# A change to a kernel

A Trainium2 kernel in Tile for eight cores. Each change is traced through the code before it is run; then its result is given, and at the end why.

## The inputs

From the reference program:

~~~python
kernel_name = 'mk_seq_postln_d1_jaxref_r8_516b1a'
~~~

The reference program's inputs, by name, type and shape, before any split over the cores:

~~~text
L0_attn_X: bfloat16 [8, 512, 128]
L0_attn_W_in: bfloat16 [644, 128]
L0_attn_conv_w: bfloat16 [384, 4]
L0_attn_conv_b: bfloat16 [384]
L0_attn_dt_bias: bfloat16 [4]
L0_attn_A_log: bfloat16 [4]
L0_attn_D: bfloat16 [4]
L0_attn_norm_w: bfloat16 [256]
L0_attn_W_out: bfloat16 [128, 256]
L0_ffn_w_qkv: bfloat16 [128, 384]
L0_ffn_w_o: bfloat16 [128, 128]
L0_ffn_g1: bfloat16 [128]
L0_ffn_b1: bfloat16 [128]
L0_ffn_wg: bfloat16 [128, 8]
L0_ffn_w1: bfloat16 [8, 128, 512]
L0_ffn_bb1: bfloat16 [8, 512]
L0_ffn_w2: bfloat16 [8, 512, 128]
L0_ffn_bb2: bfloat16 [8, 128]
L0_ffn_g2: bfloat16 [128]
L0_ffn_b2: bfloat16 [128]
~~~

## The kernel

This version passes the check below.

~~~python
import concourse.bass as bass
import concourse.tile as tile
from concourse import mybir
from concourse.replica_groups import PhysicalAddress, get_dma_mask_from_physical, logical_to_physical_core_id
F32 = mybir.dt.float32
BF16 = mybir.dt.bfloat16
ACT = mybir.ActivationFunctionType
ALU = mybir.AluOpType
EPS = 1e-5
LIMIT = 60.0
LAG = 2
def input_shard_spec():
    return {"L0_attn_X": (("core_a", "core_b", "hbm"), None, None)}
def kernel(tc, ins, outs):
    nc = tc.nc
    pe, act, dve, pool = nc.tensor, nc.scalar, nc.vector, nc.gpsimd
    out = outs[0]
    I = lambda n: ins["L0_attn_" + n]
    J = lambda n: ins["L0_ffn_" + n]
    with tc.sbuf_pool(name="cst", bufs=1) as cp, tc.sbuf_pool(name="wrk", bufs=4) as wp, \
            tc.psum_pool(name="ps", bufs=1) as pp:
        every = [cp.tile([128, 8, (256, 128, 128)[q]], BF16, name=f"every{q}") for q in range(3)]
        with tc.collective(replica_groups=[list(range(8))], shared_outs=[t[:] for t in every], sems=6) as cc:
          with tc.block(name="main", schedule_with_timeline_sim=True):
              def psm(i, shape=(128, 512), dt=F32, name="m"):
                  return pp.tile(list(shape), dt, tag=f"m{i % 4}", bufs=1, name=name)
              def pss(dt=F32, name="s"):
                  return pp.tile([128, 2, 512], dt, tag="s", bufs=2, name=name)
              xq = cp.tile([128, 4, 128], BF16, name="xq")
              nc.sync.dma_start(out=xq[:], in_=I("X")[0, :, :].rearrange("(p n) d -> p n d", n=4))
              cw = cp.tile([128, 3, 4], BF16, name="cw")
              nc.scalar.dma_start(out=cw[:], in_=I("conv_w")[:, :].rearrange("(p n) k -> p n k", n=3))
              wdt = cp.tile([4, 128], BF16, name="wdt")
              nc.sync.dma_start(out=wdt[:], in_=I("W_in")[640:644, :])
              win = cp.tile([128, 3, 128], BF16, name="win")
              nc.scalar.dma_start(out=win[:], in_=I("W_in")[256:640, :].rearrange("(p n) d -> p n d", n=3))
              dtb = cp.tile([1, 4], BF16, name="dtb")
              nc.sync.dma_start(out=dtb[:], in_=I("dt_bias")[:].unsqueeze(0))
              alog = cp.tile([128, 4], BF16, name="alog")
              nc.scalar.dma_start(out=alog[:], in_=I("A_log")[:].partition_broadcast(128))
              wz = cp.tile([128, 2, 128], BF16, name="wz")
              nc.sync.dma_start(out=wz[:], in_=I("W_in")[0:256, :].rearrange("(p n) d -> p n d", n=2))
              cb = cp.tile([1, 384], BF16, name="cb")
              nc.scalar.dma_start(out=cb[:], in_=I("conv_b")[:].unsqueeze(0))
              xs = cp.tile([128, 4, 128], BF16, name="xs")
              nc.sync.dma_start(out=xs[:], in_=I("X")[0, :, :].rearrange("(n p) d -> p n d", p=128))
              dvec = cp.tile([128, 4], BF16, name="dvec")
              nc.sync.dma_start(out=dvec[:], in_=I("D")[:].partition_broadcast(128))
              nw = cp.tile([128, 2], BF16, name="nw")
              nc.sync.dma_start(out=nw[:], in_=I("norm_w")[:].rearrange("(n p) -> p n", p=128))
              wout = cp.tile([128, 256], BF16, name="wout")
              nc.sync.dma_start(out=wout[:], in_=I("W_out")[:, :])
              wqkv = cp.tile([128, 384], BF16, name="wqkv")
              nc.sync.dma_start(out=wqkv[:], in_=J("w_qkv")[:, :])
              wo = cp.tile([128, 128], BF16, name="wo")
              nc.sync.dma_start(out=wo[:], in_=J("w_o")[:, :])
              gb = {}
              for n in ("g1", "b1", "g2", "b2"):
                  gb[n] = cp.tile([128, 128], BF16, name=n)
                  nc.sync.dma_start(out=gb[n][:], in_=J(n)[:].partition_broadcast(128))
              wg = cp.tile([128, 8], BF16, name="wg")
              nc.sync.dma_start(out=wg[:], in_=J("wg")[:, :])
              bb1 = cp.tile([32, 128], BF16, name="bb1")
              nc.sync.dma_start(out=bb1[:], in_=J("bb1")[:, :].rearrange("e (c f) -> (e c) f", f=128))
              bb2 = cp.tile([128, 4, 128], BF16, name="bb2")
              pool.memset(bb2[:], 0.0)
              for i in range(4):
                  nc.sync.dma_start(out=bb2[32 * i:32 * i + 8, i, :], in_=J("bb2")[:, :])
              w1s = cp.tile([128, 8, 512], BF16, name="w1s")
              w2s = cp.tile([128, 8, 4, 128], BF16, name="w2s")
              for k in range(2):
                  nc.sync.dma_start(out=w1s[:, 4 * k:4 * k + 4, :],
                                    in_=J("w1")[4 * k:4 * k + 4, :, :].rearrange("e d f -> d e f"))
              for k in range(4):
                  nc.sync.dma_start(out=w2s[:, 2 * k:2 * k + 2, :, :].rearrange("f e c d -> f (e c) d"),
                                    in_=J("w2")[2 * k:2 * k + 2, :, :].rearrange("e (c f) d -> f (e c) d", f=128))
              def select(t, op, fill, pat, cm, base=0):
                  pool.affine_select(out=t, in_=t, compare_op=op, fill=fill, base=base,
                                     pattern=pat, channel_multiplier=cm)
              wu = cp.tile([128, 512], BF16, name="wu")
              dve.memset(wu[:], 0.0)
              ident = cp.tile([128, 128], BF16, name="ident")
              pool.memset(ident[:], 0.0)
              select(ident[:], ALU.not_equal, 1.0, [[-1, 128]], 1)
              xtp = cp.tile([128, 515], BF16, name="xtp")
              dve.memset(xtp[:, 0:3], 0.0)
              ones = cp.tile([1, 128], BF16, name="ones")
              dve.memset(ones[:], 1.0)
              mhalf = cp.tile([128, 1], F32, name="mhalf")
              dve.memset(mhalf[:], -0.5)
              epst = cp.tile([128, 1], F32, name="epst")
              dve.memset(epst[:], EPS)
              onesf = cp.tile([128, 128], F32, name="onesf")
              dve.memset(onesf[:], 1.0)
              Uf = cp.tile([128, 128], F32, name="Uf")
              pool.memset(Uf[:], 1.0)
              select(Uf[:], ALU.is_ge, 0.0, [[1, 128]], -1)
              Lf = cp.tile([128, 128], F32, name="Lf")
              pool.memset(Lf[:], 1.0)
              select(Lf[:], ALU.is_gt, 0.0, [[-1, 128]], 1)
              identz = cp.tile([128, 128], BF16, name="identz")
              pool.tensor_copy(identz[:], ident[:])
              pool.memset(identz[0:1, 0:1], 0.0)
              ident4 = cp.tile([128, 512], BF16, name="ident4")
              pool.tensor_copy(ident4[:].rearrange("p (h e) -> p h e", h=4), ident[:].unsqueeze(1).to_broadcast([128, 4, 128]))
              identf = cp.tile([128, 128], F32, name="identf")
              pool.tensor_copy(identf[:], ident[:])
              act.preload_act_table_set("natural_log_exp_and_others")
              pA = pss(name="pA")
              pB = pss(name="pB")
              def warm(n, w, r):
                  for k in range(n):
                      pe.matmul(pA[:, 0, 0:r.free_size()], lhsT=w, rhs=r, start=True, stop=True)
              warm(7, wu[:, 0:128], wu[:])
              lastexp, lastsel = [None], [None]
              xbc = cp.tile([128, 4, 384], BF16, name="xbc")
              zs = cp.tile([128, 4, 256], BF16, name="zs")
              def project(i):
                  pxz = pss(name="pxz")
                  xk = [xtp[:, 128 * i + k:128 * i + k + 128] for k in range(4)]
                  for k in range(4):
                      pe.matmul(pxz[:, 0, 0:384], lhsT=xk[k], rhs=wkt[:, k, :], start=(k == 0), stop=False)
                  pe.matmul(pxz[:, 0, 0:384], lhsT=ones[:, 0:128], rhs=cb[:], start=False, stop=True)
                  pe.matmul(pxz[:, 1, 0:256], lhsT=xk[3], rhs=wzt[:, 0:256], start=True, stop=True)
                  act.activation(xbc[:, i], pxz[:, 0, 0:384], ACT.Silu)
                  lastexp[0] = act.activation(zs[:, i], pxz[:, 1, 0:256], ACT.Silu)
                  return pxz
              px = psm(3, (128, 4, 128), BF16)
              for i in range(4):
                  pe.transpose(px[:, i, :], xq[:, i, :], ident[:])
              dve.tensor_copy(xtp[:, 3:515].rearrange("d (p n) -> d n p", n=4), px[:])
              wzt = cp.tile([128, 260], BF16, name="wzt")
              pz = pA[:, 1, 0:130].bitcast(BF16)
              pe.transpose(pz[:, 256:260], wdt[:], ident[0:4, 0:4])
              act.copy(wzt[:, 256:260], pz[:, 256:260])
              wkt = cp.tile([128, 4, 384], BF16, name="wkt")
              cwf = cp.tile([128, 3, 4], F32, name="cwf")
              dve.tensor_copy(cwf[:], cw[:])
              dg = [cp.tile([128, 4, 128], BF16, name=f"dg{c}") for c in range(3)]
              pk = []
              for c in range(3):
                  for k in range(4):
                      if k == 3:
                          act.activation(dg[c][:, k, :], ident[:], ACT.Copy, scale=cwf[:, c, k:k + 1])
                      else:
                          dve.tensor_scalar(dg[c][:, k, :], ident[:], cwf[:, c, k:k + 1], None, ALU.mult)
                  pk.append(psm(c, (128, 4, 128)))
                  pe.matmul(pk[c][:].rearrange("p a b -> p (a b)"), lhsT=win[:, c, :],
                            rhs=dg[c][:].rearrange("p a b -> p (a b)"), start=True, stop=True)
              pdt = pB[:, 0, 0:16]
              for i in range(4):
                  pe.matmul(pdt[:, 4 * i:4 * i + 4], lhsT=xtp[:, 3 + 128 * i:131 + 128 * i],
                            rhs=wzt[:, 256:260], start=True, stop=False)
                  pe.matmul(pdt[:, 4 * i:4 * i + 4], lhsT=ones[:, 0:128], rhs=dtb[:], start=False, stop=True)
              aexp = cp.tile([128, 4], F32, name="aexp")
              act.activation(aexp[:], alog[:], ACT.Exp)
              absv = cp.tile([128, 16], F32, name="absv")
              act.activation(absv[:], pdt, ACT.Abs)
              ev = cp.tile([128, 16], F32, name="ev")
              act.activation(ev[:], absv[:], ACT.Exp, scale=-1.0)
              lv = cp.tile([128, 16], F32, name="lv")
              act.activation(lv[:], ev[:], ACT.Ln, bias=1.0)
              dt = cp.tile([128, 16], F32, name="dt")
              dve.scalar_tensor_tensor(dt[:], in0=pdt, scalar=0.0, in1=lv[:], op0=ALU.max, op1=ALU.add)
              dA = cp.tile([128, 16], F32, name="dA")
              dve.scalar_tensor_tensor(dA[:].rearrange("p (i h) -> p i h", h=4),
                                       in0=dt[:].rearrange("p (i h) -> p i h", h=4), scalar=-1.0,
                                       in1=aexp[:].unsqueeze(1).to_broadcast([128, 4, 4]),
                                       op0=ALU.mult, op1=ALU.mult)
              af = cp.tile([128, 16], F32, name="af")
              act.activation(af[:], dA[:], ACT.Exp)
              p3 = pB[:, 1, 0:48]
              pe.matmul(p3[:, 0:16], lhsT=Uf[:], rhs=dA[:], start=True, stop=True)
              pe.matmul(p3[:, 16:32], lhsT=Lf[:], rhs=dA[:], start=True, stop=True)
              pe.matmul(p3[:, 32:48], lhsT=onesf[:], rhs=dA[:], start=True, stop=True)
              e3 = cp.tile([128, 48], F32, name="e3")
              dte = act.activation(e3[:], p3, ACT.Exp)
              for c in range(2):
                  pe.transpose(pz[:, c * 128:(c + 1) * 128], wz[:, c, :], ident[:])
              wk3 = wkt[:].rearrange("d k (p c) -> d c k p", c=3)
              dve.tensor_copy(wk3[:, 0], pk[0][:])
              act.copy(wk3[:, 1], pk[1][:])
              dve.tensor_copy(wk3[:, 2], pk[2][:])
              act.copy(wzt[:, 0:256].rearrange("d (p c) -> d c p", c=2), pz[:, 0:256].rearrange("d (c p) -> d c p", c=2))
              warm(4, ident[:], dg[0][:].rearrange("p a b -> p (a b)")[:, 0:256])
              warm(4, ident[:], xtp[:, 256:512])
              warm(3, ident[:], xtp[:, 0:256])
              with tc.issue_after(dte.ins):
                  act.preload_act_table_set("silu_and_others")
                  project(0)
              ah = cp.tile([128, 16], BF16, name="ah")
              dve.tensor_copy(ah[:], af[:])
              al = cp.tile([128, 16], BF16, name="al")
              started = dve.tensor_sub(al[:], af[:], ah[:])
              dtw = cp.tile([128, 16], F32, name="dtw")
              pool.tensor_mul(dtw[:], dt[:], e3[:, 16:32])
              ecum = e3[:, 0:16]
              etot = e3[:, 32:48]
              dD = cp.tile([128, 4, 128], BF16, name="dD")
              pool.tensor_mul(dD[:], ident[:].unsqueeze(1).to_broadcast([128, 4, 128]),
                              dvec[:].unsqueeze(2).to_broadcast([128, 4, 128]))
              NOSYNC = mybir.DependencyInfo(mybir.DependencyClass.NoSync, mybir.DependencyReason.DATA)
              def after(a, b):
                  tc.add_manual_dep(a.ins, b.ins.name, NOSYNC, reason="one PSUM bank")
              wot = cp.tile([128, 2, 128], BF16, name="wot")
              H = [None] * 4
              x1 = cp.tile([128, 4, 128], F32, name="x1")
              x1t = cp.tile([128, 512], BF16, name="x1t")
              x1b = cp.tile([128, 4, 128], BF16, name="x1b")
              xx2 = cp.tile([128, 4, 128], BF16, name="xx2")
              def stats(src):
                  st = wp.tile([128, 6], F32, name="st")
                  dve.bn_stats(st[:], src)
                  mv = wp.tile([128, 2], F32, name="mv")
                  dve.bn_aggr(mv[:], st[:])
                  rs = wp.tile([128, 1], F32, name="rs")
                  dve.tensor_scalar(rs[:], mv[:, 1:2], EPS, None, ALU.add)
                  pool.tensor_tensor(rs[:], rs[:], mhalf[:], ALU.pow)
                  return mv[:, 0:1], rs[:]
              def h4(ap):
                  return ap.rearrange("p (h e) -> p h e", h=4)
              def mamba_tile(i):
                  hs = slice(4 * i, 4 * i + 4)
                  tsl = slice(128 * i, 128 * i + 128)
                  if i > 0:
                      project(i)
                  yield
                  pab = psm(i, (128, 4, 128))
                  for h in range(4):
                      for n, t in enumerate((ah, al)):
                          pe.matmul(pab[:, h, :], lhsT=t[:, 4 * i + h:4 * i + h + 1].to_broadcast([128, 128]),
                                    rhs=identz[:], start=(n == 0), stop=(n == 1))
                  E = wp.tile([128, 512], BF16, name="E")
                  dve.tensor_tensor_scan(out=E[:], data0=pab[:].rearrange("p a b -> p (a b)"),
                                         data1=ident4[:], initial=0.0, op0=ALU.mult, op1=ALU.add)
                  yield
                  x_, z_ = xbc[:, i, 0:256], zs[:, i]
                  p2 = psm(i)
                  pbc = p2[0:64, 0:128].bitcast(BF16)
                  for c in range(2):
                      pe.transpose(pbc[:, 128 * c:128 * c + 128], xbc[:, i, 256 + 64 * c:320 + 64 * c], ident[:])
                  bc = wp.tile([64, 2, 128], BF16, name="bc")
                  act.copy(bc[:].rearrange("p a b -> p (a b)"), pbc)
                  pe.matmul(p2[:, 128:256], lhsT=bc[:, 0, :], rhs=bc[:, 1, :], start=True, stop=True)
                  gm = wp.tile([128, 128], BF16, name="gm")
                  act.copy(gm[:], p2[:, 128:256])
                  xdt = wp.tile([128, 256], BF16, name="xdt")
                  dve.tensor_mul(h4(xdt[:]), h4(x_), dt[:, hs].unsqueeze(2).to_broadcast([128, 4, 64]))
                  M = wp.tile([128, 4, 128], BF16, name="M")
                  dve.tensor_mul(M[:], E[:].rearrange("p (h e) -> p h e", h=4),
                                 gm[:].unsqueeze(1).to_broadcast([128, 4, 128]))
                  if i < 3:
                      xw = wp.tile([128, 256], BF16, name="xw")
                      pool.tensor_mul(h4(xw[:]), h4(x_), dtw[:, hs].unsqueeze(2).to_broadcast([128, 4, 64]))
                      pst = p2[0:64, 256:512]
                      pe.matmul(pst, lhsT=xbc[:, i, 256:320], rhs=xw[:], start=True, stop=True)
                      hb = cp.tile([64, 256], BF16, name=f"hb{i}")
                      if i == 0:
                          act.copy(hb[:], pst)
                      else:
                          ht = wp.tile([64, 256], F32, name="ht")
                          pool.tensor_mul(h4(ht[:]), h4(H[i - 1][:]),
                                          etot[0:64, hs].unsqueeze(2).to_broadcast([64, 4, 64]))
                          dve.tensor_add(hb[:], ht[:], pst)
                      H[i] = hb
                  if i > 0:
                      ez = wp.tile([128, 256], BF16, name="ez")
                      pool.tensor_mul(h4(ez[:]), h4(z_), ecum[:, hs].unsqueeze(2).to_broadcast([128, 4, 64]))
                  yield
                  py = psm(i)
                  if i > 0:
                      last = pe.matmul(py[:, 256:512], lhsT=bc[:, 1, :], rhs=H[i - 1][:], start=True, stop=True)
                  else:
                      last = None
                  for h in range(4):
                      e = slice(64 * h, 64 * h + 64)
                      a = pe.matmul(py[:, e], lhsT=dD[:, h, :], rhs=x_[:, e], start=True, stop=False)
                      b = pe.matmul(py[:, e], lhsT=M[:, h, :], rhs=xdt[:, e], start=False, stop=True)
                      if last is not None:
                          after(a, last)
                      after(b, a)
                      last = b
                  yg = wp.tile([128, 256], BF16, name="yg")
                  if i > 0:
                      y1 = wp.tile([128, 256], BF16, name="y1")
                      dve.tensor_mul(y1[:], py[:, 256:512], ez[:])
                      y2 = wp.tile([128, 256], BF16, name="y2")
                      dve.tensor_mul(y2[:], py[:, 0:256], z_)
                      dve.tensor_add(yg[:], y1[:], y2[:])
                  else:
                      dve.tensor_mul(yg[:], py[:, 0:256], z_)
                  sq = wp.tile([128, 256], BF16, name="sq")
                  ss = wp.tile([128, 1], F32, name="ss")
                  act.activation(sq[:], yg[:], ACT.Square, accum_out=ss[:])
                  rr = wp.tile([128, 1], F32, name="rr")
                  pool.tensor_scalar(rr[:], ss[:], 256.0 * EPS, None, ALU.add)
                  pool.tensor_tensor(rr[:], rr[:], mhalf[:], ALU.pow)
                  yield
                  p4 = psm(i)
                  pt = p4[:, 0:128].bitcast(BF16)
                  for c in range(2):
                      pe.transpose(pt[:, 128 * c:128 * c + 128], yg[:, c * 128:(c + 1) * 128], ident[:])
                  ygt = wp.tile([128, 2, 128], BF16, name="ygt")
                  act.copy(ygt[:].rearrange("p a b -> p (a b)"), pt)
                  po = p4[:, 128:256]
                  for c in range(2):
                      pe.matmul(po, lhsT=ygt[:, c, :], rhs=wot[:, c, :], start=(c == 0), stop=(c == 1))
                  r = wp.tile([128, 128], F32, name="r")
                  dve.scalar_tensor_tensor(r[:], in0=po, scalar=rr[:], in1=xx2[:, i, :], op0=ALU.mult, op1=ALU.add)
                  m, rs = stats(r[:])
                  dve.tensor_scalar(x1b[:, i, :], r[:], m, rs, ALU.subtract, ALU.mult)
                  pool.tensor_scalar(x1[:, i, :], r[:], m, rs, ALU.subtract, ALU.mult)
                  yield
                  ptx = p4[:, 256:320].bitcast(BF16)
                  pe.transpose(ptx, x1b[:, i, :], ident[:])
                  act.copy(x1t[:, tsl], ptx)
                  pq = psm(i, (128, 3, 128))
                  pe.matmul(pq[:, 0, :], lhsT=wqkv[:, 0:128], rhs=x1t[:, tsl], start=True, stop=True)
                  pe.matmul(pq[:, 1, :], lhsT=wqkv[:, 128:256], rhs=x1t[:, tsl], start=True, stop=True)
                  pe.matmul(pq[:, 2, :], lhsT=x1t[:, tsl], rhs=wqkv[:, 256:384], start=True, stop=True)
                  act.copy(qkt[:, :, tsl], pq[:, 0:2, :])
                  dve.tensor_mul(ktm[:, :, tsl], qkt[:, 1, tsl].unsqueeze(1).to_broadcast([128, 4, 128]), pm4[:])
                  dve.tensor_copy(va[:, i, :, 0:8], pq[:, 2, :].rearrange("p (h e) -> p h e", e=8))
                  yield
              va = cp.tile([128, 4, 16, 9], BF16, name="va")
              pool.memset(va[:], 1.0)
              cmask = cp.tile([128, 128], BF16, name="cmask")
              pool.tensor_copy(cmask[:], Uf[:])
              qkt = cp.tile([128, 2, 512], BF16, name="qkt")
              ktm = cp.tile([128, 4, 512], BF16, name="ktm")
              hT = cp.tile([128, 512], BF16, name="hT")
              wgf = cp.tile([128, 8], F32, name="wgf")
              wts = cp.tile([128, 4, 32], F32, name="wts")
              pool.memset(wts[:], 0.0)
              hx = cp.tile([128, 4, 128], F32, name="hx")
              t8 = cp.tile([128, 4, 8], F32, name="t8")
              lg = cp.tile([128, 4, 8], F32, name="lg")
              acc = cp.tile([128, 4, 128], F32, name="acc")
              x1b2 = cp.tile([128, 4, 128], F32, name="x1b2")
              def scores(i, m0, j0):
                  tsl = slice(128 * i, 128 * i + 128)
                  nb = i + 1
                  nm = 4 // nb
                  sc = pss()
                  for mi in range(nm):
                      for kb in range(nb):
                          for jj in range(2):
                              j = j0 + jj
                              c0 = (mi * nb + kb) * 128
                              pe.matmul(sc[:, jj, c0:c0 + 128],
                                        lhsT=ktm[32 * j:32 * j + 32, m0 + mi, 128 * kb:128 * kb + 128],
                                        rhs=qkt[32 * j:32 * j + 32, 0, tsl], start=True, stop=True)
                  n = nm * nb * 128
                  P = wp.tile([128, 2, 512], BF16, name="P", bufs=6)
                  lastexp[0] = act.activation(P[:, :, 0:n], sc[:, :, 0:n], ACT.Exp, scale=8.0 ** -0.5)
                  Pd = P[:, :, 0:n].rearrange("p j (m k q) -> p j m k q", m=nm, k=nb)[:, :, :, i, :]
                  if j0:
                      dve.tensor_mul(Pd, Pd, cmask[:].unsqueeze(1).unsqueeze(1).to_broadcast([128, 2, nm, 128]))
                  else:
                      lastsel[0] = pool.affine_select(out=Pd, in_=Pd, compare_op=ALU.is_ge, fill=0.0, base=0,
                                         pattern=[[0, 2], [0, nm], [1, 128]], channel_multiplier=-1)
                  return P
              def values(i, m0, j0, P, po):
                  nb = i + 1
                  nm = 4 // nb
                  for mi in range(nm):
                      for jj in range(2):
                          h = (j0 + jj) * 4 + m0 + mi
                          for kb in range(nb):
                              c0 = (mi * nb + kb) * 128
                              pe.matmul(po[:, h, :], lhsT=P[:, jj, c0:c0 + 128], rhs=va[:, kb, h, :],
                                        start=(kb == 0), stop=(kb == nb - 1))
              def at(t, i):
                  if isinstance(i, int):
                      return t[:, i, :]
                  return t[:, bass.ds(i, 1), :].rearrange("p a b -> p (a b)")
              def post_tile(i, pa, po):
                  tsl = slice(128 * i, 128 * i + 128) if isinstance(i, int) else bass.ds(i * 128, 128)
                  rc = wp.tile([128, 16], F32, name="rc")
                  dve.reciprocal(rc[:], po[:, :, 8])
                  on = wp.tile([128, 16, 8], BF16, name="on")
                  dve.tensor_mul(on[:], po[:, :, 0:8], rc[:].unsqueeze(2).to_broadcast([128, 16, 8]))
                  pt = pa[:, 144:208].bitcast(BF16)
                  pe.transpose(pt, on[:].rearrange("p a b -> p (a b)"), ident[:])
                  ont = wp.tile([128, 128], BF16, name="ont")
                  dve.tensor_copy(ont[:], pt)
                  yield
                  pw = pa[:, 208:336]
                  pe.matmul(pw, lhsT=ont[:], rhs=wo[:], start=True, stop=True)
                  r = wp.tile([128, 128], F32, name="r2")
                  dve.tensor_add(r[:], pw, at(x1, i))
                  m, rs = stats(r[:])
                  t1 = wp.tile([128, 128], F32, name="t1")
                  dve.scalar_tensor_tensor(t1[:], in0=r[:], scalar=m, in1=gb["g1"][:], op0=ALU.subtract, op1=ALU.mult)
                  static = isinstance(i, int)
                  h1x = at(hx, i) if static else wp.tile([128, 128], F32, name="h1x")[:]
                  dve.scalar_tensor_tensor(h1x, in0=t1[:], scalar=rs, in1=gb["b1"][:], op0=ALU.mult, op1=ALU.add)
                  yield
                  if not static:
                      pool.tensor_copy(at(hx, i), h1x)
                  pth = pa[:, 336:464]
                  pe.transpose(pth, h1x, identf[:])
                  hTf = wp.tile([128, 128], F32, name="hTf")
                  dve.tensor_copy(hTf[:], pth)
                  if static and i == 3:
                      act.copy(hT[:, tsl], pth)
                  else:
                      pool.tensor_copy(hT[:, tsl], hTf[:])
                  pl = pa[:, 464:472]
                  pe.matmul(pl, lhsT=hTf[:], rhs=wgf[:], start=True, stop=True)
                  dve.max(at(t8, i), pl)
                  dve.tensor_copy(at(lg, i), pl)
                  yield
              def gate(t0, t1):
                  n, t = t1 - t0, slice(t0, t1)
                  mid = wp.tile([128, n], F32, name="mid", bufs=1)
                  dve.tensor_add(mid[:], t8[:, t, 0], t8[:, t, 1])
                  el = wp.tile([128, n, 8], F32, name="el", bufs=1)
                  dve.scalar_tensor_tensor(el[:], in0=mid[:].unsqueeze(2).to_broadcast([128, n, 8]), scalar=-0.5,
                                           in1=lg[:, t, :], op0=ALU.mult, op1=ALU.add)
                  th = wp.tile([128, n, 8], F32, name="th", bufs=1)
                  act.activation(th[:], el[:], ACT.Tanh)
                  mk = wp.tile([128, n, 8], F32, name="mk", bufs=1)
                  dve.tensor_tensor(mk[:], lg[:, t, :], t8[:, t, 1:2].to_broadcast([128, n, 8]), ALU.is_ge)
                  dve.tensor_scalar(th[:], th[:], 0.5, 0.5, ALU.mult, ALU.add)
                  dve.tensor_mul(wts[:, t, 0:8], th[:], mk[:])
                  ptw = psm(0, (128, 128))
                  pe.transpose(ptw[:], wts[:].rearrange("p a b -> p (a b)"), identf[:])
                  wT = wp.tile([128, 128], BF16, name="wT", bufs=1)
                  dve.tensor_copy(wT[:], ptw[:])
                  pb = psm(1, (128, n, 128))
                  pe.matmul(pb[:].rearrange("p a b -> p (a b)"), lhsT=wT[:], rhs=bb2[:, t, :].rearrange("p a b -> p (a b)"),
                            start=True, stop=True)
                  dve.tensor_add(acc[:, t, :], pb[:], hx[:, t, :])
              smap = cp.tile([128, 16], F32, name="smap")
              pool.memset(smap[:], 1.0)
              select(smap[:], ALU.is_ge, 0.0, [[-8, 16]], 1)
              select(smap[:], ALU.is_ge, 0.0, [[8, 16]], -1, base=7)
              def guard():
                  qk = wp.tile([128, 2], F32, name="qk")
                  dve.tensor_reduce(out=qk[:], in_=qkt[:], axis=mybir.AxisListType.X, op=ALU.max,
                                    apply_absolute_value=True)
                  qp = wp.tile([128, 1], F32, name="qp")
                  dve.tensor_mul(qp[:], qk[:, 0:1], qk[:, 1:2])
                  pb = psm(0, (1, 16))
                  pe.matmul(pb[:], lhsT=qp[:], rhs=smap[:], start=True, stop=True)
                  mb = wp.tile([1, 1], F32, name="mb")
                  dve.tensor_reduce(out=mb[:], in_=pb[:], axis=mybir.AxisListType.X, op=ALU.max)
                  flag = wp.tile([1, 1], mybir.dt.int32, name="flag")
                  dve.tensor_scalar(flag[:], mb[:], LIMIT * 8.0 ** 0.5, None, ALU.is_le)
                  return flag
              def safe_attn(pa3):
                  negm = wp.tile([128, 4, 512], F32, name="negm", bufs=1)
                  pool.memset(negm[:], 0.0)
                  for i in range(4):
                      pool.affine_select(out=negm[:, i, :], in_=negm[:, i, :], compare_op=ALU.is_ge, fill=-3e38,
                                         base=128 * i, pattern=[[-1, 512]], channel_multiplier=1)
                  def rows(i, pa):
                      tsl = slice(128 * i, 128 * i + 128) if isinstance(i, int) else bass.ds(i * 128, 128)
                      po = pa[:, 0:144].rearrange("p (h e) -> p h e", e=9)
                      with tc.For_i(0, 16) as h:
                          K1 = wp.tile([128, 512], BF16, name="K1", bufs=2)
                          dve.tensor_scalar(K1[:], qkt[:, 1, :], smap[:, bass.ds(h, 1)], None, ALU.mult)
                          sc = pss()
                          pe.matmul(sc[:, 0, :], lhsT=qkt[:, 0, tsl], rhs=K1[:], start=True, stop=True)
                          S = wp.tile([128, 512], F32, name="S", bufs=2)
                          dve.tensor_add(S[:], sc[:, 0, :], at(negm, i))
                          mx = wp.tile([128, 1], F32, name="mx")
                          dve.tensor_reduce(out=mx[:], in_=S[:], axis=mybir.AxisListType.X, op=ALU.max)
                          dve.tensor_scalar(mx[:], mx[:], -(8.0 ** -0.5), None, ALU.mult)
                          P = wp.tile([128, 512], BF16, name="Ps", bufs=2)
                          act.activation(P[:], S[:], ACT.Exp, bias=mx[:], scale=8.0 ** -0.5)
                          pt = psm(1, (128, 4, 128), BF16)
                          for kb in range(4):
                              pe.transpose(pt[:, kb, :], P[:, 128 * kb:128 * kb + 128], ident[:])
                          PT = wp.tile([128, 4, 128], BF16, name="PT", bufs=2)
                          dve.tensor_copy(PT[:], pt[:])
                          for kb in range(4):
                              pe.matmul(po[:, bass.ds(h, 1), :].rearrange("p a b -> p (a b)"), lhsT=PT[:, kb, :],
                                        rhs=va[:, kb, bass.ds(h, 1), :].rearrange("p a b -> p (a b)"),
                                        start=(kb == 0), stop=(kb == 3))
                      return po
                  with tc.For_i(0, 3) as i:
                      pa = psm(0, name="pa")
                      po = rows(i, pa)
                      for _ in post_tile(i, pa, po):
                          pass
                  rows(3, pa3)
              mt = [mamba_tile(i) for i in range(4)]
              def go(order):
                  for i in order:
                      next(mt[i])
              go([0, 0, 1, 1, 0])
              with tc.issue_after(started.ins):
                  nwf = cp.tile([128, 2], F32, name="nwf")
                  dve.tensor_scalar(nwf[:], nw[:], 16.0, None, ALU.mult)
                  pwo = pss(BF16)
                  for c in range(2):
                      pe.transpose(pwo[:, 0, c * 128:(c + 1) * 128], wout[:, c * 128:(c + 1) * 128], ident[:])
                  for c in range(2):
                      act.activation(wot[:, c, :], pwo[:, 0, c * 128:(c + 1) * 128], ACT.Copy, scale=nwf[:, c:c + 1])
                  pool.tensor_scalar(xx2[:], xs[:], 2.0, None, ALU.mult)
                  pm4 = cp.tile([128, 4, 128], BF16, name="pm4")
                  pm = cp.tile([128, 4], F32, name="pm")
                  pmt = cp.tile([128, 4, 4], F32, name="pmt")
                  pool.memset(pmt[:], 1.0)
                  select(pmt[:], ALU.is_ge, 0.0, [[-8, 4], [-32, 4]], 1)
                  select(pmt[:], ALU.is_ge, 0.0, [[8, 4], [32, 4]], -1, base=7)
                  dve.tensor_reduce(out=pm[:], in_=pmt[:], axis=mybir.AxisListType.X, op=ALU.add)
                  pool.tensor_copy(pm4[:], pm[:].unsqueeze(2).to_broadcast([128, 4, 128]))
                  pool.tensor_copy(wgf[:], wg[:])
              go([0, 2, 2, 1, 0, 1, 0, 3, 3, 2, 1, 2, 1, 3, 2, 3, 2, 3, 3])
              with tc.issue_after(lastexp[0].ins):
                  act.preload_act_table_set("exp_and_others")
              steps = [(i, m0, j0) for i in range(4) for m0 in range(0, 4, 4 // (i + 1)) for j0 in (0, 2)]
              P, pas, post = {}, {}, []
              for k in range(len(steps) + LAG):
                  if k < len(steps):
                      P[k] = scores(*steps[k])
                  if k == len(steps) - 4:
                      flag = guard()
                      ok = nc.values_load(flag[:], min_val=0, max_val=1)
                  if k >= LAG:
                      i, m0, j0 = steps[k - LAG]
                      if i not in pas:
                          pa = psm(i, name="pa")
                          pas[i] = pa, pa[:, 0:144].rearrange("p (h e) -> p h e", e=9)
                      values(i, m0, j0, P.pop(k - LAG), pas[i][1])
                      for p in post:
                          next(p, None)
                      if i < 3 and steps[k - LAG + 1][0] != i:
                          post.append(post_tile(i, *pas[i]))
              with tc.If(ok < 1, preferred_fallthrough_block=False) as cmp:
                  safe_attn(pas[3][0])
              pre = act.preload_act_table_set("gelu_apprx_tanh_and_others")
              tc.add_manual_dep(pre.ins, cmp.cond_inst.name, NOSYNC, reason="the table of the experts")
              for _ in post_tile(3, *pas[3]):
                  pass
              bb1t = cp.tile([128, 32], F32, name="bb1t")
              p = psm(0, (128, 32), BF16)
              pe.transpose(p[:], bb1[:], ident[0:32, 0:32])
              dve.tensor_copy(bb1t[:], p[:])
              def moe(e, g, nt):
                  n = 128 * nt
                  for c2 in range(2):
                      s = pss()
                      for cc in range(2):
                          c = 2 * c2 + cc
                          pe.matmul(s[:, cc, 0:n], lhsT=w1s[:, e, c * 128:(c + 1) * 128], rhs=hT[:, 0:n],
                                    start=True, stop=True)
                      for cc in range(2):
                          c = 2 * c2 + cc
                          act.activation(g[:, c, 0:n], s[:, cc, 0:n], ACT.Gelu_apprx_tanh,
                                         bias=bb1t[:, 4 * e + c:4 * e + c + 1])
              def moe1(e0, g, parts):
                  s = pss()
                  for k in range(2):
                      e = e0 + k
                      pe.matmul(s[:, k, :], lhsT=bb1[:], start=True, stop=False,
                                rhs=ident[0:32, 4 * e:4 * e + 4].unsqueeze(2).to_broadcast([32, 4, 128]))
                      for c in range(4):
                          pe.matmul(s[:, k, 128 * c:128 * c + 128], lhsT=w1s[:, e, c * 128:(c + 1) * 128],
                                    rhs=hT[:, 384:512], start=False, stop=(c == 3))
                  for k in range(parts):
                      ks = slice(k * 2 // parts, (k + 1) * 2 // parts)
                      lastexp[0] = act.activation(g[:, ks, :], s[:, ks, :], ACT.Gelu_apprx_tanh)
              def moeh(e, g, t0):
                  csl = slice(128 * t0, 128 * t0 + 256)
                  s = pss()
                  sh = s[:].rearrange("p b (c t) -> p (b c) t", c=2)
                  pe.matmul(s[:, 0, :], lhsT=bb1[:], start=True, stop=False,
                            rhs=ident[0:32, 4 * e:4 * e + 2].unsqueeze(2).to_broadcast([32, 2, 256]))
                  for c in range(4):
                      pe.matmul(sh[:, c, :], lhsT=w1s[:, e, c * 128:(c + 1) * 128], rhs=hT[:, csl],
                                start=(c > 1), stop=(c > 0))
                  act.activation(g[:, 0:2, csl], sh[:, 0:2, :], ACT.Gelu_apprx_tanh)
                  for c in (2, 3):
                      lastexp[0] = act.activation(g[:, c, csl], sh[:, c, :], ACT.Gelu_apprx_tanh,
                                                  bias=bb1t[:, 4 * e + c:4 * e + c + 1])
              def combineh(e, g, t0, banks):
                  pys = [psm(b, (128, 128)) if len(banks) > 1 else None for b in banks]
                  if len(banks) == 1:
                      py = psm(banks[0], (128, 2, 128))
                      pys = [py[:, 0, :], py[:, 1, :]]
                      order = [(i, c) for i in range(2) for c in range(4)]
                  else:
                      pys = [p[:] for p in pys]
                      order = [(i, c) for c in range(4) for i in range(2)]
                  for i, c in order:
                      t = 128 * (t0 + i)
                      pe.matmul(pys[i], lhsT=g[:, c, t:t + 128], rhs=w2s[:, e, c, :], start=(c == 0), stop=(c == 3))
                  for i in range(2):
                      weigh(t0 + i, pys[i], e)
              def weigh(i, py, e):
                  return dve.scalar_tensor_tensor(acc[:, i, :], in0=py, scalar=wts[:, i, e:e + 1], in1=acc[:, i, :],
                                                  op0=ALU.mult, op1=ALU.add)
              def combine(e, g, nt):
                  py = psm(e + 2, (128, nt, 128))
                  for i in range(nt):
                      for c in range(4):
                          pe.matmul(py[:, i, :], lhsT=g[:, c, 128 * i:128 * i + 128], rhs=w2s[:, e, c, :],
                                    start=(c == 0), stop=(c == 3))
                  for i in range(nt):
                      weigh(i, py[:, i, :], e)
              def combine1(e0, g, bank):
                  py = psm(bank, (128, 2, 128))
                  for k in range(2):
                      for c in range(4):
                          pe.matmul(py[:, k, :], lhsT=g[:, k, 128 * c:128 * c + 128], rhs=w2s[:, e0 + k, c, :],
                                    start=(c == 0), stop=(c == 3))
                      weigh(3, py[:, k, :], e0 + k)
              mine = [t[:, 0, :] for t in every]
              sel = cp.tile([128, 2, 2, 128], BF16, name="sel")
              pool.memset(sel[:], 0.0)
              for a in range(2):
                  for n in range(2):
                      select(sel[:, a, n, :], ALU.not_equal, 1.0, [[-2, 128]], 1, base=128 * a - n)
              def tstats(srcs, name, root):
                  n = len(srcs)
                  mv = cp.tile([128, n, 2], F32, name="mv" + name)
                  for k, src in enumerate(srcs):
                      st = cp.tile([128, 6], F32, name=f"st{name}{k}")
                      dve.bn_stats(st[:], src)
                      dve.bn_aggr(mv[:, k, :], st[:])
                  rs = cp.tile([128, n], F32, name="rs" + name)
                  if root:
                      act.activation(rs[:], mv[:, :, 1], ACT.Sqrt, bias=epst[:])
                      dve.reciprocal(rs[:], rs[:])
                  else:
                      dve.tensor_scalar(rs[:], mv[:, :, 1], EPS, None, ALU.add)
                      pool.tensor_tensor(rs[:], rs[:], mhalf[:].to_broadcast([128, n]), ALU.pow)
                  return [mv[:, k, 0:1] for k in range(n)], [rs[:, k:k + 1] for k in range(n)]
              def finish(tiles, outs_, name, root):
                  m, rs = tstats([acc[:, i, :] for i in tiles], name + "a", root)
                  u = [cp.tile([128, 128], F32, name=f"u{i}") for i in tiles]
                  for k, i in enumerate(tiles):
                      dve.scalar_tensor_tensor(u[k][:], in0=acc[:, i, :], scalar=m[k], in1=gb["g2"][:],
                                               op0=ALU.subtract, op1=ALU.mult)
                  for k, i in enumerate(tiles):
                      dve.scalar_tensor_tensor(u[k][:], in0=u[k][:], scalar=rs[k], in1=x1b2[:, i, :],
                                               op0=ALU.mult, op1=ALU.add)
                  m, rs = tstats([t[:] for t in u], name + "b", root)
                  for k, i in enumerate(tiles):
                      dve.tensor_scalar(outs_[k], u[k][:], m[k], rs[k], ALU.subtract, ALU.mult)
              def gtile():
                  return wp.tile([128, 4, 512], BF16, name="g", bufs=6)
              G = [gtile(), gtile()]
              K = wp.tile([128, 2, 512], BF16, name="k", bufs=1)
              moe(0, G[0], 3)
              moe(1, G[1], 3)
              gate(0, 3)
              moe1(0, K, 1)
              for i in range(4):
                  pool.tensor_add(x1b2[:, i, :], x1[:, i, :], gb["b2"][:])
              G.append(gtile())
              moe(2, G[2], 4)
              combine(0, G[0], 3)
              gate(3, 4)
              G.append(gtile())
              moe(3, G[3], 4)
              combine(1, G[1], 3)
              combine1(0, K, 0)
              G += [gtile() for e in range(4)]
              moeh(4, G[4], 0)
              combine(2, G[2], 4)
              moeh(5, G[5], 0)
              combine(3, G[3], 4)
              moeh(6, G[6], 0)
              combineh(4, G[4], 0, [2])
              moeh(7, G[7], 0)
              combineh(5, G[5], 0, [3])
              moeh(4, G[4], 2)
              combineh(6, G[6], 0, [0])
              combineh(7, G[7], 0, [1])
              moeh(5, G[5], 2)
              fin = [cp.tile([128, 128], BF16, name=f"fin{i}") for i in range(2)]
              finish([0, 1], [f[:] for f in fin], "A", False)
              pf = psm(2, (128, 2, 128))
              for n in range(2):
                  for a in range(2):
                      pe.matmul(pf[:, n, :], lhsT=sel[:, a, n, :], rhs=fin[a][:], start=(a == 0), stop=(a == 1))
              combineh(4, G[4], 2, [3])
              moeh(6, G[6], 2)
              combineh(5, G[5], 2, [0])
              moeh(7, G[7], 2)
              combineh(6, G[6], 2, [1])
              with tc.issue_after(lastexp[0].ins):
                  act.preload_act_table_set("sqrt_and_others")
              combineh(7, G[7], 2, [3, 0])
              finish([2, 3], [mine[1], mine[2]], "C", True)
              act.copy(mine[0], pf[:].rearrange("p a b -> p (a b)"))
          for arm in tc.SwitchCoreId([mybir.EngineType.Pool, mybir.EngineType.SP, mybir.EngineType.Activation]):
              rank = arm.logical % 8
              cores = [logical_to_physical_core_id(arm.logical - rank + r, arm.node_id_4) for r in range(8)]
              masks = [get_dma_mask_from_physical(c, cores[0]) for c in cores]
              root = PhysicalAddress.from_phys(cores[0], node_id=arm.node_id_4)
              if rank:
                  for q in range(3):
                      cc.remote_dma(every[q][:, rank, :], mine[q], remote_sem=cc.sems[2 * q + rank // 4], pid=root.pnc,
                                    routing_id=root.rid, dma_engine_mask=masks[rank])
                  continue
              cc.wait_entry_barrier(synchronizes=[])
              for q in range(3):
                  if q == 0:
                      rows = out[:, 0:256, :].rearrange("r (p n) d -> p r (n d)", n=2)
                  else:
                      rows = out[:, 128 + 128 * q:256 + 128 * q, :].rearrange("r p d -> p r d")
                  for k, ranks in enumerate(((1, 2, 3), (4, 5, 6, 7))):
                      cc.wait_inc(cc.sems[2 * q + k], sum(masks[r].bit_count() for r in ranks),
                                  acquire=[every[q][:, ranks[0]:ranks[-1] + 1, :]])
                      eng = nc.scalar if q == 2 and k else nc.sync
                      eng.dma_start(out=rows[:, 4 * k:4 * k + 4, :], in_=every[q][:, 4 * k:4 * k + 4, :])
~~~

## The check

Each version is built for the chip and then run in the instruction-level simulator with its race detector on. The run must end, and the outputs must be finite and agree with the reference within bounds. A version can fail by a data race, a semaphore race, a deadlock, NaN or inf, wrong values, a read of memory that it has not written, or a refusal by the build. The simulator fills memory that was never written with NaN and refuses most reads of bytes that still belong to an earlier tile. Tile gives a tile its slot at its first write; tiles of one tag take their slots in the order in which the code first writes them, while other ready work may be reordered; a deadlock over slots is found when the kernel is built.

## Change 1, to the kernel above

~~~diff
--- before.py
+++ after.py
@@ -9,6 +9,7 @@
 EPS = 1e-5
 LIMIT = 60.0
 LAG = 2
+FILL = 60
 def input_shard_spec():
     return {"L0_attn_X": (("core_a", "core_b", "hbm"), None, None)}
 def kernel(tc, ins, outs):
@@ -449,7 +450,7 @@
                   flag = wp.tile([1, 1], mybir.dt.int32, name="flag")
                   dve.tensor_scalar(flag[:], mb[:], LIMIT * 8.0 ** 0.5, None, ALU.is_le)
                   return flag
-              def safe_attn(pa3):
+              def safe_attn(pa3, sc):
                   negm = wp.tile([128, 4, 512], F32, name="negm", bufs=1)
                   pool.memset(negm[:], 0.0)
                   for i in range(4):
@@ -461,7 +462,6 @@
                       with tc.For_i(0, 16) as h:
                           K1 = wp.tile([128, 512], BF16, name="K1", bufs=2)
                           dve.tensor_scalar(K1[:], qkt[:, 1, :], smap[:, bass.ds(h, 1)], None, ALU.mult)
-                          sc = pss()
                           pe.matmul(sc[:, 0, :], lhsT=qkt[:, 0, tsl], rhs=K1[:], start=True, stop=True)
                           S = wp.tile([128, 512], F32, name="S", bufs=2)
                           dve.tensor_add(S[:], sc[:, 0, :], at(negm, i))
@@ -513,7 +513,12 @@
               with tc.issue_after(lastexp[0].ins):
                   act.preload_act_table_set("exp_and_others")
               steps = [(i, m0, j0) for i in range(4) for m0 in range(0, 4, 4 // (i + 1)) for j0 in (0, 2)]
+              def up(e, s, c2, n):
+                  for cc in range(2):
+                      c = 2 * c2 + cc
+                      pe.matmul(s[:, cc, 0:n], lhsT=w1s[:, e, c * 128:(c + 1) * 128], rhs=hT[:, 0:n], start=True, stop=True)
               P, pas, post = {}, {}, []
+              bb1t = cp.tile([128, 32], F32, name="bb1t")
               for k in range(len(steps) + LAG):
                   if k < len(steps):
                       P[k] = scores(*steps[k])
@@ -530,24 +535,30 @@
                           next(p, None)
                       if i < 3 and steps[k - LAG + 1][0] != i:
                           post.append(post_tile(i, *pas[i]))
+                          if i == 0:
+                              p = pas[0][0][:, 472:488].bitcast(BF16)
+                              pe.transpose(p, bb1[:], ident[0:32, 0:32])
+                              dve.tensor_copy(bb1t[:], p)
+              fill = psm(1)
+              for k in range(FILL):
+                  pe.matmul(fill[:, 0:128], lhsT=ident[:], rhs=hT[:, 128:256], start=True, stop=True)
+              early = [pss() for c2 in range(2)]
+              for c2 in range(2):
+                  up(0, early[c2], c2, 384)
               with tc.If(ok < 1, preferred_fallthrough_block=False) as cmp:
-                  safe_attn(pas[3][0])
+                  safe_attn(pas[3][0], early[0])
+                  for c2 in range(2):
+                      up(0, early[c2], c2, 384)
               pre = act.preload_act_table_set("gelu_apprx_tanh_and_others")
               tc.add_manual_dep(pre.ins, cmp.cond_inst.name, NOSYNC, reason="the table of the experts")
               for _ in post_tile(3, *pas[3]):
                   pass
-              bb1t = cp.tile([128, 32], F32, name="bb1t")
-              p = psm(0, (128, 32), BF16)
-              pe.transpose(p[:], bb1[:], ident[0:32, 0:32])
-              dve.tensor_copy(bb1t[:], p[:])
-              def moe(e, g, nt):
+              def moe(e, g, nt, early=None):
                   n = 128 * nt
                   for c2 in range(2):
-                      s = pss()
-                      for cc in range(2):
-                          c = 2 * c2 + cc
-                          pe.matmul(s[:, cc, 0:n], lhsT=w1s[:, e, c * 128:(c + 1) * 128], rhs=hT[:, 0:n],
-                                    start=True, stop=True)
+                      s = early[c2] if early else pss()
+                      if not early:
+                          up(e, s, c2, n)
                       for cc in range(2):
                           c = 2 * c2 + cc
                           act.activation(g[:, c, 0:n], s[:, cc, 0:n], ACT.Gelu_apprx_tanh,
@@ -568,13 +579,9 @@
                   csl = slice(128 * t0, 128 * t0 + 256)
                   s = pss()
                   sh = s[:].rearrange("p b (c t) -> p (b c) t", c=2)
-                  pe.matmul(s[:, 0, :], lhsT=bb1[:], start=True, stop=False,
-                            rhs=ident[0:32, 4 * e:4 * e + 2].unsqueeze(2).to_broadcast([32, 2, 256]))
                   for c in range(4):
-                      pe.matmul(sh[:, c, :], lhsT=w1s[:, e, c * 128:(c + 1) * 128], rhs=hT[:, csl],
-                                start=(c > 1), stop=(c > 0))
-                  act.activation(g[:, 0:2, csl], sh[:, 0:2, :], ACT.Gelu_apprx_tanh)
-                  for c in (2, 3):
+                      pe.matmul(sh[:, c, :], lhsT=w1s[:, e, c * 128:(c + 1) * 128], rhs=hT[:, csl], start=True, stop=True)
+                  for c in range(4):
                       lastexp[0] = act.activation(g[:, c, csl], sh[:, c, :], ACT.Gelu_apprx_tanh,
                                                   bias=bb1t[:, 4 * e + c:4 * e + c + 1])
               def combineh(e, g, t0, banks):
@@ -646,14 +653,15 @@
                   return wp.tile([128, 4, 512], BF16, name="g", bufs=6)
               G = [gtile(), gtile()]
               K = wp.tile([128, 2, 512], BF16, name="k", bufs=1)
-              moe(0, G[0], 3)
+              moe(0, G[0], 3, early)
               moe(1, G[1], 3)
+              G.append(gtile())
+              moeh(2, G[2], 0)
               gate(0, 3)
               moe1(0, K, 1)
               for i in range(4):
                   pool.tensor_add(x1b2[:, i, :], x1[:, i, :], gb["b2"][:])
-              G.append(gtile())
-              moe(2, G[2], 4)
+              moeh(2, G[2], 2)
               combine(0, G[0], 3)
               gate(3, 4)
               G.append(gtile())
~~~

### Trace

**Step 1: the hunks in order.**
- `FILL = 60` is a new constant.
- `safe_attn(pa3, sc)` takes its score tile from outside; the in-loop `sc = pss()` goes (tag `s`).
- `up(e, s, c2, n)` is new: PE writes `s[:, cc, 0:n]` from `w1s` and `hT`. `bb1t` is created before the attention loop.
- At `i == 0` the `bb1` transpose goes to `pas[0][0][:, 472:488]` (tag `m0`), with a DVE copy to `bb1t`.
- `fill = psm(1)` gets 60 matmuls; `early` is two `pss()` tiles filled before the `If`, and refilled inside it.
- The old `bb1` block on `psm(0)` goes; `moe` accepts `early`.
- `moeh` loses its bias matmul and the merged activation.
- `moe(0, G[0], 3, early)`; expert 2 becomes `moeh(2, G[2], 0)` and `moeh(2, G[2], 2)`.

**Step 2: the new transpose.** With `LAG = 2` and 2+4+8+8 = 22 steps, `i == 0` and the next step's tile differing happens at k-LAG = 1, so k = 3, once. `pas[0]` exists by then. Columns 472:488 are 16 fp32 words, bytes 1888 to 1952 of a 2048-byte bank, and 32 bf16 after the bitcast. The output is [128, 32] from `bb1` [32, 128] against `ident[0:32, 0:32]`, all bf16. Do these columns meet another use? `po` holds 0:144, `pt` 144:208, `pw` 208:336, `pth` 336:464 and `pl` 464:472. They are disjoint.

Does the transpose spoil an open sum? The Trainium skill says a 2-byte transpose clears the bank's written bits as a first matmul does, but not the data. For tile 0, `nb = 1`, so each `values` matmul has start and stop both true, and all of them precede the transpose. Later groups in the bank each begin with start. No partial sum is open.

**Step 3: bank sharing at that point.** DVE reads `p`, while PE soon writes `pt` in the same bank. Both are accesses to one tile, `pa`, and accesses by two engines to one bank of a tile are ordered by the generated dependencies. The variable `p` is rebound by `for p in post`, but the copy has already been emitted. `bb1` was written by its own DMA near the start; `bb1t` is read first in `moe`. The source is there before the reader.

**Step 4: tag `m0` and `m1` turnover.** Guard's `psm(0)` comes at k = 18. `post_tile(0)`, appended at k = 3, has three yields and is spent by k = 7, so `pas[0]` has its last access long before. `fill = psm(1)` follows `pas[1]`: `post_tile(1)` is appended when step 5 is done (k = 7) and ends by k = 11. `post_tile(2)` is appended at k = 15 and ends by k = 19, inside the 24 trips. So the `fill` write waits only on finished code. `fill` is never read; its release depends on its matmuls alone. Its source `hT[:, 128:256]` comes from `post_tile(1)`. In `safe_attn`, `psm(1)` and `psm(0)` are next on those tags and wait for nothing later than themselves.

**Step 5: the two `s` slots held across the `If`.** Tag `s` has `bufs=2`, each slot two banks. Together with four `m` banks that is all eight. `early[0]` and `early[1]` take both slots until `moe(0)`. Does anything between them ask for a third? `safe_attn` would have, through its in-loop `pss()`, but that line is removed and it now writes `early[0]`. `post_tile(3)` uses only `pas[3]`. `moe(0, ..., early)` takes `s = early[c2]` and calls no `pss()`. The first new request is in `moe(1)`, after the readers of `early`. The first writes of `early` need the last score tiles released by their `Exp`, all emitted earlier. No cycle over slots.

**Step 6: contents of `early` on both paths.** Not taken: `up(0, early[c2], c2, 384)` writes `s[:, cc, 0:384]` for c = 0,1 and then 2,3. It reads `hT[:, 0:384]`, produced by `post_tile` 0, 1 and 2, which Step 4 shows are all emitted by k = 19. Columns 384:512 are not needed, since `moe(0)` reads `0:n` with n = 384.

Taken: the loop overwrites `early[0][:, 0, :]`, and `post_tile` rewrites `hT` for tiles 0 to 2. Stale values would then reach the gelu. The two `up` calls after `safe_attn` inside the `If` rewrite all four banks from the new `hT`. Both paths agree with the old computation.

Inside the `For_i`, trip h+1's matmul overwrites what trip h's `dve.tensor_add(S[:], sc[:, 0, :], ...)` reads. The default back edge drains the engines and has a barrier, so the single tile is safe from one trip to the next.

**Step 7: `moeh` without the bias matmul.** `sh` views [128, 2, 512] as four pieces of 256 columns: c = 0,1 in bank 0 and c = 2,3 in bank 1. Each is now one matmul with start and stop true. Does c = 1's start erase c = 0? Only the bits are cleared, as the Trainium skill's PSUM page says, and nothing accumulates afterwards, so c = 0's data stays.

Bias now arrives for every c as `bb1t[:, 4 * e + c]`. `bb1` rows are `(e c)`, so column 4e + c of the transpose is that expert's block. The `[128, 1]` fp32 pointer operand is the form already used for c = 2, 3. Activation reads and PE writes fall on one tile, so they are ordered. Values match within rounding.

**Step 8: expert 2 split.** `moeh(2, G[2], 0)` writes columns 0:256 for all four c; the second call writes 256:512, after `post_tile(3)` filled `hT[:, 384:512]`. `combine(2, G[2], 4)` reads 0:512, all written. First writes under tag `g` stay in order G0, G1, G2, G3 and on; with six slots, G6 needs G0, whose `combine(0)` precedes it. The `s` requests run `moe(1)`, `moeh(2,0)`, `moe1`, `moeh(2,2)`, `moe(3)`, each consumed by its own activations. `K` comes from `moe1` before `combine1`.

**Step 9: activation tables and the last pointer.** `gate`'s Tanh and the gelus stay after `pre`. The `bb1t` copy is on DVE, so no ACT table is involved. `lastexp[0]` before the sqrt preload is `moeh(7, G[7], 2)` with c = 3, the last gelu; the other ones precede it on the in-order ACT queue. The preload does not cut in before a gelu.

**Step 10: weighing.** No operand breaks an engine rule, every new read has a prior writer, and SBUF does not grow. The riskiest access is `early[0]`, used as scratch inside the conditional; the second pair of `up` calls in the `If` closes it. What remains is the builder's treatment of PSUM tiles live across a conditional, for which `pas[3]` has the same pattern of use. The forecast is that the version passes.

Verdict before the run: it passes the check (chance of passing: 88 in 100).

### Result

The version passed the check.

## Why change 1 passed

A near version deadlocked:

~~~text
concourse.bass_interp.DeadlockException: Deadlock detected!
Tile s_1247 (needed by I-1220, BassTileLoopBlock from kernel.py::483) is waiting for a slot of tag 's' (without tag= or offset=, a tile's tag is its name) of pool 'ps' (bufs=2); all of that tag's slots are held by s_1199, s_1200.
If the tiles on a line above must be live at the same time, raise bufs= for their tag or give some of them another tag.
Core 0, ins I-1296, BassTileLoopBlock from kernel.py::461 deadlocked waiting for instruction I-1262, InstTensorCopy from kernel.py::477 to start in instruction I-1296
[cut]
~~~

From that version to this one (the hunks that bear on the fault; 3 others are left out):

~~~diff
--- before.py
+++ after.py
@@ -450,5 +451,5 @@
                   dve.tensor_scalar(flag[:], mb[:], LIMIT * 8.0 ** 0.5, None, ALU.is_le)
                   return flag
-              def safe_attn(pa3):
+              def safe_attn(pa3, sc):
                   negm = wp.tile([128, 4, 512], F32, name="negm", bufs=1)
                   pool.memset(negm[:], 0.0)
@@ -462,5 +463,4 @@
                           K1 = wp.tile([128, 512], BF16, name="K1", bufs=2)
                           dve.tensor_scalar(K1[:], qkt[:, 1, :], smap[:, bass.ds(h, 1)], None, ALU.mult)
-                          sc = pss()
                           pe.matmul(sc[:, 0, :], lhsT=qkt[:, 0, tsl], rhs=K1[:], start=True, stop=True)
                           S = wp.tile([128, 512], F32, name="S", bufs=2)
@@ -539,9 +536,16 @@
                       if i < 3 and steps[k - LAG + 1][0] != i:
                           post.append(post_tile(i, *pas[i]))
+                          if i == 0:
+                              p = pas[0][0][:, 472:488].bitcast(BF16)
+                              pe.transpose(p, bb1[:], ident[0:32, 0:32])
+                              dve.tensor_copy(bb1t[:], p)
+              fill = psm(1)
+              for k in range(FILL):
+                  pe.matmul(fill[:, 0:128], lhsT=ident[:], rhs=hT[:, 128:256], start=True, stop=True)
               early = [pss() for c2 in range(2)]
               for c2 in range(2):
                   up(0, early[c2], c2, 384)
               with tc.If(ok < 1, preferred_fallthrough_block=False) as cmp:
-                  safe_attn(pas[3][0])
+                  safe_attn(pas[3][0], early[0])
                   for c2 in range(2):
                       up(0, early[c2], c2, 384)
~~~

The place most likely to break is tag `s`: `pss()` has `bufs=2`. The two `early` tiles are first written before `tc.If`, and their last reads are the activations of `moe(0, G[0], 3, early)` after it, so both slots are taken throughout the conditional. A third tile of that tag first written inside could get a slot only after code that comes behind it.

The near version did this. Its `safe_attn(pa3)` called `sc = pss()` inside the `For_i` while `early` was live. The message names the case: tile `s_1247`, needed by a `BassTileLoopBlock`, waits for a slot of tag `s`, all held by `s_1199` and `s_1200`, which from the code are the two `early` tiles.

Here that line is gone. The call is `safe_attn(pas[3][0], early[0])`, so the loop writes a slot already held, and no other `pss()` stands between `early` and `moe(1, G[1], 3)`. The borrowed tile is overwritten, and the two `up(0, early[c2], c2, 384)` calls inside the `If` restore it. The deciding rule, that a slot is taken at first write and a slot deadlock is found at build, comes from the check's text; the message shows both slots of the tag held.

On a chip. No chip run of this version is shown, and a pass in the simulator leaves that open.

The trace in hindsight. Step 5 decided it: both slots held across the `If`, and the in-loop request removed. The recounts agree: 22 steps, transpose at k = 3, guard at k = 18, eight banks, `post_tile(2)` spent at k = 19.

Step 10 names as closing line the refill by `up`, which guards values; the deadlock is closed by the lost `sc = pss()`. Its remark on builder treatment across a conditional was a guess, and the pass settles the slot doubt. Step 9 assumes, without a printed line, that the earlier gelus stay ahead of the last one once scheduled; the pass does not print that order. Whether the guarded arm executed is not printed, so its values count as not run.

To carry over. When tiles are first written before a conditional and read after it, count the slots of their tag and look for any further first write of that tag inside the arm. If an arm borrows a live tile instead, check that it is rewritten before the later read.
